# Preparation of the DRAM scratch that holds tokens sorted by expert for the MoE feed-forward

A Trainium2 kernel in Tile, reviewed for correctness before it was run.

## The reference

~~~python
import numpy as np
import jax
import jax.numpy as jnp
def _softmax(x, axis=-1):
    return jax.nn.softmax(x, axis=axis)
def _gelu(x):
    return jax.nn.gelu(x, approximate=True)
def _silu(x):
    return jax.nn.silu(x)
def _sigmoid(x):
    return jax.nn.sigmoid(x)
def _layernorm(x, axis=-1, eps=1e-05):
    m = jnp.mean(x, axis=axis, keepdims=True)
    v = jnp.var(x, axis=axis, keepdims=True)
    return (x - m) / jnp.sqrt(v + eps)
def _scatter_add(tgt, idx, src, axis=0):
    return tgt.at[idx].add(src)
def _segment_sum(src, seg, n):
    return jax.ops.segment_sum(src, seg, n)
kernel_name = 'mk_macaron_d1_jaxref_r4_27bbfe'
def setup_inputs(seed: int=0):
    np.random.seed(seed)
    _w = jnp.asarray
    def _L0_attn_setup():
        import jax, jax.numpy as jnp
        import numpy as np
        B, T, D = (1, 512, 512)
        H, DK, DV, M = (16, 64, 128, 64)
        KEY_DIM, VALUE_DIM = (H * DK, H * DV)
        EPS = 1e-05
        CLAMP_MIN, CLAMP_MAX = (-32.0, 32.0)
        XAVIER_GAIN = 2.0 ** (-2.5)
        def _chunk_abc(q, k, v, s):
            scale = q.shape[-1] ** (-0.5)
            z = jax.lax.cumlogsumexp(s, axis=2)
            g = jnp.exp(jnp.concatenate([z[:, :, :1], z[:, :, :-1]], axis=2) - z)
            p = jnp.exp(s - z)
            tfirst = lambda x: jnp.moveaxis(x, 2, 0)
            qT, kT, vT, pT, gT = map(tfirst, (q * scale, k, v, p, g))
            b, h = (q.shape[0], q.shape[1])
            hk0 = jnp.zeros((b, h, q.shape[-1], s.shape[-1]), q.dtype)
            def step_k(hk, x):
                q_t, k_t, p_t, g_t = x
                hk = hk * g_t[:, :, None, :] + k_t[..., None] * p_t[:, :, None, :]
                return (hk, jnp.einsum('bhk,bhkm->bhm', q_t, hk))
            _, okT = jax.lax.scan(step_k, hk0, (qT, kT, pT, gT))
            pvT = jax.nn.softmax(okT, axis=-1)
            hv0 = jnp.zeros((b, h, s.shape[-1], v.shape[-1]), q.dtype)
            def step_v(hv, x):
                pv_t, v_t, p_t, g_t = x
                hv = hv * g_t[..., None] + p_t[..., None] * v_t[:, :, None, :]
                return (hv, jnp.einsum('bhm,bhmv->bhv', pv_t, hv))
            _, ovT = jax.lax.scan(step_v, hv0, (pvT, vT, pT, gT))
            return jnp.moveaxis(ovT, 0, 2)
        key = jax.random.key(seed)
        ks = jax.random.split(key, 8)
        def w(k, fan_in, fan_out):
            std = XAVIER_GAIN * np.sqrt(2.0 / (fan_in + fan_out))
            return jax.random.normal(k, (fan_in, fan_out), jnp.float32) * std
        return {'hidden_states': jax.random.normal(ks[0], (B, T, D), jnp.float32), 'Wq': w(ks[1], D, KEY_DIM), 'Wk': w(ks[2], D, KEY_DIM), 'Wv': w(ks[3], D, VALUE_DIM), 'Wg': w(ks[4], D, VALUE_DIM), 'Ws': w(ks[5], D, H * M), 'Wo': w(ks[6], VALUE_DIM, D), 'g_norm_weight': jnp.ones((DV,), jnp.float32)}
    _L0_attn_in = _L0_attn_setup()
    def _L0_ffn_setup():
        import jax, jax.numpy as jnp
        import numpy as np
        DIM = 512
        HIDDEN = 2048
        NUM_EXPERTS = 2
        BATCH, SEQ = (4, 256)
        key = jax.random.key(seed)
        k1, k2, k3, k4 = jax.random.split(key, 4)
        x = jax.random.normal(k1, (BATCH, SEQ, DIM), dtype=jnp.float32)
        w_router = jax.random.normal(k2, (NUM_EXPERTS, DIM), dtype=jnp.float32) * (1.0 / np.sqrt(DIM))
        w_fc = jax.random.normal(k3, (NUM_EXPERTS, HIDDEN, DIM), dtype=jnp.float32) * (1.0 / np.sqrt(DIM))
        w_proj = jax.random.normal(k4, (NUM_EXPERTS, DIM, HIDDEN), dtype=jnp.float32) * (1.0 / np.sqrt(HIDDEN))
        return {'x': x, 'w_router': w_router, 'w_fc': w_fc, 'w_proj': w_proj}
    _L0_ffn_in = _L0_ffn_setup()
    _d = {'L0_attn_hidden_states': _L0_attn_in['hidden_states'], 'L0_attn_Wq': _L0_attn_in['Wq'], 'L0_attn_Wk': _L0_attn_in['Wk'], 'L0_attn_Wv': _L0_attn_in['Wv'], 'L0_attn_Wg': _L0_attn_in['Wg'], 'L0_attn_Ws': _L0_attn_in['Ws'], 'L0_attn_Wo': _L0_attn_in['Wo'], 'L0_attn_g_norm_weight': _L0_attn_in['g_norm_weight'], 'L0_ffn_w_router': _L0_ffn_in['w_router'], 'L0_ffn_w_fc': _L0_ffn_in['w_fc'], 'L0_ffn_w_proj': _L0_ffn_in['w_proj']}
    _x0 = _d['L0_attn_hidden_states']
    _d['L0_attn_hidden_states'] = jax.random.normal(jax.random.fold_in(jax.random.key(seed), 1), (2, 1024, 512), dtype=_x0.dtype)
    del _x0
    return _d
def reference(L0_attn_hidden_states, L0_attn_Wq, L0_attn_Wk, L0_attn_Wv, L0_attn_Wg, L0_attn_Ws, L0_attn_Wo, L0_attn_g_norm_weight, L0_ffn_w_router, L0_ffn_w_fc, L0_ffn_w_proj):
    def _L0_attn_ref(hidden_states, Wq, Wk, Wv, Wg, Ws, Wo, g_norm_weight):
        import jax, jax.numpy as jnp
        import numpy as np
        B, T, D = (1, 512, 512)
        H, DK, DV, M = (16, 64, 128, 64)
        KEY_DIM, VALUE_DIM = (H * DK, H * DV)
        EPS = 1e-05
        CLAMP_MIN, CLAMP_MAX = (-32.0, 32.0)
        XAVIER_GAIN = 2.0 ** (-2.5)
        def _chunk_abc(q, k, v, s):
            scale = q.shape[-1] ** (-0.5)
            z = jax.lax.cumlogsumexp(s, axis=2)
            g = jnp.exp(jnp.concatenate([z[:, :, :1], z[:, :, :-1]], axis=2) - z)
            p = jnp.exp(s - z)
            tfirst = lambda x: jnp.moveaxis(x, 2, 0)
            qT, kT, vT, pT, gT = map(tfirst, (q * scale, k, v, p, g))
            b, h = (q.shape[0], q.shape[1])
            hk0 = jnp.zeros((b, h, q.shape[-1], s.shape[-1]), q.dtype)
            def step_k(hk, x):
                q_t, k_t, p_t, g_t = x
                hk = hk * g_t[:, :, None, :] + k_t[..., None] * p_t[:, :, None, :]
                return (hk, jnp.einsum('bhk,bhkm->bhm', q_t, hk))
            _, okT = jax.lax.scan(step_k, hk0, (qT, kT, pT, gT))
            pvT = jax.nn.softmax(okT, axis=-1)
            hv0 = jnp.zeros((b, h, s.shape[-1], v.shape[-1]), q.dtype)
            def step_v(hv, x):
                pv_t, v_t, p_t, g_t = x
                hv = hv * g_t[..., None] + p_t[..., None] * v_t[:, :, None, :]
                return (hv, jnp.einsum('bhm,bhmv->bhv', pv_t, hv))
            _, ovT = jax.lax.scan(step_v, hv0, (pvT, vT, pT, gT))
            return jnp.moveaxis(ovT, 0, 2)
        b, t, _ = hidden_states.shape
        to_heads = lambda x, d: jnp.transpose(x.reshape(b, t, H, d), (0, 2, 1, 3))
        q = to_heads(hidden_states @ Wq, DK)
        k = to_heads(hidden_states @ Wk, DK)
        v = to_heads(hidden_states @ Wv, DV)
        s = jnp.clip(to_heads(hidden_states @ Ws, M), CLAMP_MIN, CLAMP_MAX)
        o = jnp.transpose(_chunk_abc(q, k, v, s), (0, 2, 1, 3))
        g = (hidden_states @ Wg).reshape(b, t, H, DV)
        o = o * jax.lax.rsqrt(jnp.mean(jnp.square(o), axis=-1, keepdims=True) + EPS) * g_norm_weight
        o = o * (g * jax.nn.sigmoid(g))
        return o.reshape(b, t, VALUE_DIM) @ Wo
    def _L0_ffn_ref(x, w_router, w_fc, w_proj):
        import jax, jax.numpy as jnp
        import numpy as np
        DIM = 512
        HIDDEN = 2048
        NUM_EXPERTS = 2
        BATCH, SEQ = (4, 256)
        bsz, seq, dim = x.shape
        num_experts = w_router.shape[0]
        x_flat = x.reshape(-1, dim)
        logits = x_flat @ w_router.T
        probs = jax.nn.softmax(logits, axis=-1)
        top_idx = jnp.argmax(probs, axis=-1)
        top_weight = jnp.take_along_axis(probs, top_idx[:, None], axis=1)[:, 0]
        h = jnp.einsum('nd,ehd->enh', x_flat, w_fc)
        a = jnp.square(jnp.where(h >= 0, h, 0.5 * h))
        expert_out = jnp.einsum('enh,edh->end', a, w_proj)
        mask = (top_idx[None, :] == jnp.arange(num_experts)[:, None]).astype(x.dtype)
        out = jnp.einsum('end,en->nd', expert_out, mask * top_weight[None, :])
        return out.reshape(bsz, seq, dim)
    x = L0_attn_hidden_states
    x = x + 0.5 * _L0_ffn_ref(_layernorm(x, axis=-1), L0_ffn_w_router, L0_ffn_w_fc, L0_ffn_w_proj)
    x = x + _L0_attn_ref(_layernorm(x, axis=-1), L0_attn_Wq, L0_attn_Wk, L0_attn_Wv, L0_attn_Wg, L0_attn_Ws, L0_attn_Wo, L0_attn_g_norm_weight)
    x = x + 0.5 * _L0_ffn_ref(_layernorm(x, axis=-1), L0_ffn_w_router, L0_ffn_w_fc, L0_ffn_w_proj)
    return x
_drawn_inputs = setup_inputs
def setup_inputs(seed=0):
    import zlib
    import numpy as np
    out = dict(_drawn_inputs(seed))
    spreads = {'L0_attn_g_norm_weight': (1.0, 0.6)}
    factors = {'L0_attn_Wq': 64.0,
     'L0_attn_Wk': 64.0,
     'L0_attn_Wv': 2.853,
     'L0_attn_Wg': 2.726,
     'L0_attn_Ws': 33.692}
    for name, (base, spread) in spreads.items():
        noise = np.random.default_rng([zlib.crc32(name.encode()), seed]).standard_normal(out[name].shape)
        drawn = base * np.exp(spread * noise) if base else spread * noise
        out[name] = jnp.asarray(drawn.astype(out[name].dtype))
    for name, factor in factors.items():
        out[name] = (out[name] * factor).astype(out[name].dtype)
    return out
~~~

## The kernel before

This version passed the check below.

~~~python
from contextlib import ExitStack
import concourse.bass as bass
import concourse.tile as tile
from concourse import mybir
from concourse.bass import ts
from concourse.masks import make_identity
from concourse._compat import with_exitstack
F32 = mybir.dt.float32
AF = mybir.ActivationFunctionType
ALU = mybir.AluOpType
AX = mybir.AxisListType
P = 128
B, T, D = 2, 1024, 512
NT = B * T // P
NBLK = B * T // 512
DC = D // P
NE, HID = 2, 2048
HQ = 512
NHQ = HID // HQ
H, DK, DV, M = 16, 64, 128, 64
HG = 4
NG = H // HG
NPR = HG // 2
NC = T // P
EPS = 1e-5
PASSES = (4, 4, 4, 2, 2, 1)
NPASS = len(PASSES)
STARTS = [P * sum(PASSES[:j]) for j in range(NPASS)]
NSLOT = P * sum(PASSES)
@with_exitstack
def tile_macaron(
    ctx: ExitStack,
    tc: tile.TileContext,
    x_in: bass.AP,
    w_fc: bass.AP,
    w_proj: bass.AP,
    w_router: bass.AP,
    w_q: bass.AP,
    w_ks: bass.AP,
    w_v: bass.AP,
    w_g: bass.AP,
    w_o: bass.AP,
    g_norm: bass.AP,
    out: bass.AP,
):
    nc = tc.nc
    PSUM = bass.MemoryType.PSUM
    const = ctx.enter_context(tc.tile_pool(name="const", bufs=1))
    xpool = ctx.enter_context(tc.tile_pool(name="xres", bufs=1))
    xtp = ctx.enter_context(tc.tile_pool(name="xnT", bufs=NBLK))
    wpool = ctx.enter_context(tc.tile_pool(name="weights", bufs=7))
    work = ctx.enter_context(tc.tile_pool(name="work", bufs=2))
    small = ctx.enter_context(tc.tile_pool(name="small", bufs=3))
    ps2 = ctx.enter_context(tc.tile_pool(name="ps2", bufs=2, space=PSUM))
    ps1 = ctx.enter_context(tc.tile_pool(name="ps1", bufs=1, space=PSUM))
    x = []
    for i in range(NT):
        xt = xpool.tile([P, D], F32, tag=f"x{i}", name=f"x{i}")
        nc.sync.dma_start(out=xt, in_=x_in[i])
        x.append(xt)
    ident = const.tile([P, P], F32, tag="ident", name="ident")
    make_identity(nc, ident)
    ones = const.tile([P, P], F32, tag="ones", name="ones")
    nc.gpsimd.memset(ones, 1.0)
    causal = const.tile([P, NPR, P], F32, tag="causal", name="causal")
    for h in range(NPR):
        nc.gpsimd.affine_select(
            out=causal[:, h, :],
            in_=ones,
            pattern=[[1, P]],
            compare_op=ALU.is_ge,
            fill=0.0,
            base=0,
            channel_multiplier=-1,
        )
    eps = const.tile([P, 1], F32, tag="eps", name="eps")
    nc.gpsimd.memset(eps, EPS)
    strict = const.tile([P, P], F32, tag="strict", name="strict")
    nc.gpsimd.tensor_tensor(strict, causal[:, 0, :], ident, ALU.subtract)
    wr = const.tile([P, DC, NE], F32, tag="wr", name="wr")
    nc.sync.dma_start(out=wr.rearrange("p c e -> p (c e)"), in_=w_router)
    wdif = const.tile([P, DC], F32, tag="wdif", name="wdif")
    nc.vector.tensor_tensor(wdif, wr[:, :, 0], wr[:, :, 1], ALU.subtract)
    wd = const.tile([P, D], F32, tag="wd", name="wd")
    wdp = ps1.tile([P, D], F32, tag="st", name="wdp")
    for dc in range(DC):
        dg = small.tile([P, P], F32, tag="dg", name=f"dg{dc}", bufs=2)
        nc.vector.tensor_scalar(dg, ident, wdif[:, dc : dc + 1], None, ALU.mult)
        nc.tensor.matmul(wdp[:, ts(dc, P)], lhsT=ones, rhs=dg, start=True, stop=True)
    nc.scalar.copy(wd, wdp)
    toki = const.tile([P, NT], mybir.dt.int32, tag="toki", name="toki")
    nc.gpsimd.iota(toki, pattern=[[P, NT]], base=0, channel_multiplier=1)
    tokid = const.tile([P, NT], F32, tag="tokid", name="tokid")
    nc.gpsimd.tensor_copy(tokid, toki)
    tili = const.tile([P, NT], mybir.dt.int32, tag="tili", name="tili")
    nc.gpsimd.iota(tili, pattern=[[P, NT]], base=0, channel_multiplier=0)
    tile0 = const.tile([P, NT], F32, tag="tile0", name="tile0")
    nc.gpsimd.tensor_copy(tile0, tili)
    zero16 = const.tile([P, NT], F32, tag="zero16", name="zero16")
    nc.gpsimd.memset(zero16, 0.0)
    caps = const.tile([P, NPASS], F32, tag="caps", name="caps")
    starts = const.tile([P, NPASS], F32, tag="starts", name="starts")
    for j in range(NPASS):
        nc.gpsimd.memset(caps[:, j : j + 1], float(PASSES[j] * P))
        nc.gpsimd.memset(starts[:, j : j + 1], float(STARTS[j]))
    gn = const.tile([P, 1], F32, tag="gn", name="gn")
    nc.sync.dma_start(out=gn, in_=g_norm)
    gnh = const.tile([P, 1], F32, tag="gnh", name="gnh")
    nc.vector.tensor_scalar(gnh, gn, 0.5, None, ALU.mult)
    sk_st, sv_st = [], []
    for b in range(B):
        sk = const.tile([P, NPR, 2 * M], F32, tag=f"sk{b}", name=f"sk{b}")
        sv = const.tile([P, NPR, 2 * DV], F32, tag=f"sv{b}", name=f"sv{b}")
        nc.gpsimd.memset(sk, 0.0)
        nc.gpsimd.memset(sv, 0.0)
        sk_st.append(sk)
        sv_st.append(sv)
    xs = tc.dram_tile([NSLOT, D], F32, name="xs")
    ys = tc.dram_tile([NSLOT, D], F32, name="ys")
    blank = work.tile([P, D], F32, tag="sq", name="blank")
    nc.gpsimd.memset(blank, 0.0)
    for j in range(NSLOT // P):
        nc.sync.dma_start(out=xs[ts(j, P), :], in_=blank)
    def load_w(src, name):
        t = wpool.tile([P, src.shape[1]], F32, tag="w", name=name)
        nc.sync.dma_start(out=t, in_=src)
        return t
    def norm_stats(blk, ph):
        mv = small.tile([P, 4, 2], F32, tag="mv", name=f"mv{ph}_{blk}")
        for j in range(4):
            st = small.tile([P, 6], F32, tag="bnst", name=f"bnst{ph}_{blk}_{j}")
            nc.vector.bn_stats(st, x[blk * 4 + j])
            nc.vector.bn_aggr(mv[:, j, :], st)
        rstd = small.tile([P, 4], F32, tag="rstd", name=f"rstd{ph}_{blk}")
        nc.scalar.activation(rstd, mv[:, :, 1], AF.Sqrt, bias=eps)
        nc.vector.reciprocal(rstd, rstd)
        return mv, rstd
    def layernorm_T(blk, ph):
        mv, rstd = norm_stats(blk, ph)
        xT = xtp.tile([P, DC, 512], F32, tag="xnT", name=f"xnT{ph}_{blk}")
        for j in range(4):
            xn = work.tile([P, D], F32, tag="og", name=f"xn{ph}_{blk}_{j}")
            nc.vector.tensor_scalar(
                xn, x[blk * 4 + j], mv[:, j, 0:1], rstd[:, j : j + 1],
                ALU.subtract, ALU.mult,
            )
            tp = ps1.tile([P, DC, P], F32, tag="tr", name=f"lt{ph}_{blk}_{j}")
            for dc in range(DC):
                nc.tensor.transpose(tp[:, dc, :], xn[:, ts(dc, P)], ident)
            nc.scalar.copy(xT[:, :, ts(j, P)], tp)
        return xT
    A_TAGS = ("kET", "v", "sg", "msk")
    OP_TAGS = ((ps2, "at"), (ps2, "at"), (ps1, "ok"), (ps1, "ov"))
    def route(ph, dl):
        def t(shape, nm, dt=F32, bufs=1):
            return small.tile(shape, dt, tag=nm, name=f"{nm}{ph}", bufs=bufs)
        V = nc.vector
        e1 = t([P, NT], "e1")
        V.tensor_scalar(e1, dl, 0.0, None, ALU.is_lt)
        rp = ps1.tile([P, 2, NT], F32, tag="st", name=f"rp{ph}")
        nc.tensor.matmul(rp[:, 0, :], lhsT=strict, rhs=e1, start=True, stop=True)
        nc.tensor.matmul(rp[:, 1, :], lhsT=ones, rhs=e1, start=True, stop=True)
        mw = t([P, NT], "mw", bufs=2)
        V.scalar_tensor_tensor(mw, dl, -1.0, dl, ALU.mult, ALU.min)
        nc.scalar.activation(mw, mw, AF.Exp)
        cnt = t([P, 2, NT], "cnt")
        V.tensor_copy(cnt, rp)
        run = t([P, NT], "run")
        V.tensor_tensor_scan(run, cnt[:, 1, :], zero16, 0.0, ALU.add, ALU.add)
        R = t([P, 2, NT], "R")
        V.tensor_tensor(R[:, 1, :], run, cnt[:, 1, :], ALU.subtract)
        V.tensor_tensor(R[:, 1, :], R[:, 1, :], cnt[:, 0, :], ALU.add)
        V.tensor_tensor(R[:, 0, :], tokid, R[:, 1, :], ALU.subtract)
        k0 = t([P, 1], "k0")
        lt = t([P, NT], "lt")
        V.tensor_scalar(lt, tile0, run[:, NT - 1 : NT], float(NT * P), ALU.add, ALU.is_lt)
        V.tensor_reduce(k0, lt, AX.X, ALU.add)
        tk = t([P, NPASS], "tk")
        for j, size in enumerate(PASSES):
            V.tensor_scalar(tk[:, j : j + 1], k0, float(size), None, ALU.is_ge)
            if j + 1 < NPASS:
                V.scalar_tensor_tensor(
                    k0, tk[:, j : j + 1], -float(size), k0, ALU.mult, ALU.add
                )
        fl = t([P, NPASS], "fl", mybir.dt.int32, bufs=2)
        V.tensor_scalar(fl, tk, -1.0, 1.0, ALU.mult, ALU.add)
        own = t([P, 2, NPASS], "own")
        skip = t([P, 2, NPASS], "skip")
        first = t([P, 2, NPASS], "first")
        V.tensor_tensor(skip[:, 1, :], tk, caps, ALU.mult)
        V.tensor_tensor(skip[:, 0, :], caps, skip[:, 1, :], ALU.subtract)
        V.tensor_tensor_scan(own[:, 0, :], skip[:, 1, :], zero16[:, 0:NPASS], 0.0, ALU.add, ALU.add)
        V.tensor_tensor(first[:, 0, :], own[:, 0, :], skip[:, 1, :], ALU.subtract)
        V.tensor_tensor(first[:, 1, :], starts, first[:, 0, :], ALU.subtract)
        sl = t([P, 2, NT], "sl")
        for e in range(NE):
            cmp = t([P, NT, NPASS], "cmp", bufs=2)
            V.tensor_tensor(
                cmp, R[:, e, :].unsqueeze(2).to_broadcast([P, NT, NPASS]),
                first[:, e : e + 1, :].to_broadcast([P, NT, NPASS]), ALU.is_ge,
            )
            V.tensor_tensor(
                cmp, cmp, skip[:, e : e + 1, :].to_broadcast([P, NT, NPASS]), ALU.mult
            )
            V.tensor_reduce(sl[:, e, :].unsqueeze(2), cmp, AX.X, ALU.add)
        V.tensor_tensor(sl, sl, R, ALU.add)
        V.tensor_tensor(sl[:, 1, :], sl[:, 1, :], sl[:, 0, :], ALU.subtract)
        V.tensor_tensor(sl[:, 1, :], sl[:, 1, :], e1, ALU.mult)
        pos = t([P, NT], "pos", mybir.dt.int32, bufs=2)
        V.tensor_tensor(pos, sl[:, 0, :], sl[:, 1, :], ALU.add)
        V.tensor_scalar(mw, mw, 2.0, 2.0, ALU.mult, ALU.add)
        V.reciprocal(mw, mw)
        return pos, mw, fl
    def ffn(ph):
        dl = small.tile([P, NT], F32, tag="dl", name=f"dl{ph}", bufs=2)
        xg = []
        for blk in range(NBLK):
            mv, rstd = norm_stats(blk, ph)
            g = xtp.tile([P, 4, D], F32, tag="xnT", name=f"xg{ph}_{blk}")
            for j in range(4):
                i = blk * 4 + j
                nc.vector.tensor_scalar(
                    g[:, j, :], x[i], mv[:, j, 0:1], rstd[:, j : j + 1],
                    ALU.subtract, ALU.mult,
                )
                prod = work.tile([P, D], F32, tag="oT", name=f"pr{ph}_{i}")
                nc.vector.scalar_tensor_tensor(
                    prod, g[:, j, :], 1.0, wd, ALU.mult, ALU.mult,
                    accum_out=dl[:, i : i + 1],
                )
            xg.append(g)
        pos, mw, fl = route(ph, dl)
        for i in range(NT):
            nc.gpsimd.indirect_dma_start(
                out=xs[:, :],
                out_offset=bass.IndirectOffsetOnAxis(ap=pos[:, i : i + 1], axis=0),
                in_=xg[i // 4][:, i % 4, :],
                in_offset=None,
            )
        ex = [nc.sync.value_load(fl[0:1, j : j + 1], min_val=0, max_val=1) for j in range(NPASS)]
        def load_tokens(ps):
            raw = []
            for j in range(PASSES[ps]):
                r = work.tile([P, D], F32, tag=("og", "oT")[j % 2], name=f"xs{ph}_{ps}_{j}")
                s0 = STARTS[ps] + j * P
                nc.sync.dma_start(out=r, in_=xs[s0 : s0 + P, :])
                raw.append(r)
            return raw
        def transpose_tokens(ps, raw):
            n = PASSES[ps] * P
            xT = xtp.tile([P, DC, n], F32, tag="xnT", name=f"xsT{ph}_{ps}")
            for j, r in enumerate(raw):
                tp = ps1.tile([P, DC, P], F32, tag="tr", name=f"lt{ph}_{ps}_{j}")
                for dc in range(DC):
                    nc.tensor.transpose(tp[:, dc, :], r[:, ts(dc, P)], ident)
                nc.scalar.copy(xT[:, :, ts(j, P)], tp)
            return xT
        def load_expert(src, e, ck, name):
            t = wpool.tile([P, src.shape[2]], F32, tag="w", name=name)
            nc.sync.dma_start(
                out=t, in_=src[bass.ds(e * NHQ + ck, 1), :, :].rearrange("o p f -> p (o f)")
            )
            return t
        def hidden(ps, ck, xT, wfc):
            n = PASSES[ps] * P
            a = []
            for hc in range(HQ // P):
                nm = f"{ph}_{ps}_{ck}_{hc}"
                hp = ps2.tile([P, n], F32, tag="pj", name=f"hp{nm}")
                for dc in range(DC):
                    nc.tensor.matmul(
                        hp,
                        lhsT=wfc[:, dc * HQ + hc * P : dc * HQ + (hc + 1) * P],
                        rhs=xT[:, dc, :],
                        start=(dc == 0), stop=(dc == DC - 1),
                    )
                r = work.tile([P, n], F32, tag="th", name=f"r{nm}")
                nc.scalar.activation(r, hp, AF.Relu, scale=0.5)
                t = work.tile([P, n], F32, tag="sq", name=f"t{nm}")
                nc.vector.scalar_tensor_tensor(t, hp, 0.5, r, ALU.mult, ALU.add)
                at = work.tile([P, n], F32, tag=A_TAGS[hc], name=f"a{nm}", bufs=3)
                nc.scalar.activation(at, t, AF.Square)
                a.append(at)
            return a
        def project(ps, ck, a, wp, ops):
            for j in range(PASSES[ps]):
                if ck == 0:
                    pool, tag = OP_TAGS[j]
                    ops.append(pool.tile([P, D], F32, tag=tag, name=f"op{ph}_{ps}_{j}"))
                for hc in range(HQ // P):
                    nc.tensor.matmul(
                        ops[j], lhsT=a[hc][:, ts(j, P)], rhs=wp[:, ts(hc, D)],
                        start=(ck == 0 and hc == 0), stop=(ck == NHQ - 1 and hc == HQ // P - 1),
                    )
                if ck == NHQ - 1:
                    y = work.tile([P, D], F32, tag=("og", "oT")[j % 2], name=f"y{ph}_{ps}_{j}")
                    if j % 2:
                        nc.vector.tensor_copy(y, ops[j])
                    else:
                        nc.scalar.copy(y, ops[j])
                    s0 = STARTS[ps] + j * P
                    nc.scalar.dma_start(out=ys[s0 : s0 + P, :], in_=y)
        raw = load_tokens(0)
        xT = transpose_tokens(0, raw)
        pending = None
        for ps in range(NPASS):
            ops = []
            for ck in range(NHQ):
                wfc = load_expert(w_fc, ex[ps], ck, f"wfc{ph}_{ps}_{ck}")
                wp = load_expert(w_proj, ex[ps], ck, f"wp{ph}_{ps}_{ck}")
                if ck == 1 and ps + 1 < NPASS:
                    raw = load_tokens(ps + 1)
                a = hidden(ps, ck, xT, wfc)
                if ck == NHQ - 1 and ps + 1 < NPASS:
                    nxt = transpose_tokens(ps + 1, raw)
                if pending is not None:
                    project(*pending)
                pending = (ps, ck, a, wp, ops)
            xT = nxt
        project(*pending)
        return pos, mw
    def gather(ph, i, pos, mw):
        y = work.tile([P, D], F32, tag=A_TAGS[i % 4], name=f"yg{ph}_{i}", bufs=3)
        nc.gpsimd.indirect_dma_start(
            out=y, out_offset=None, in_=ys[:, :],
            in_offset=bass.IndirectOffsetOnAxis(ap=pos[:, i : i + 1], axis=0),
        )
        nc.vector.scalar_tensor_tensor(x[i], y, mw[:, i : i + 1], x[i], ALU.mult, ALU.add)
    class Unit:
        pass
    def attention(ph, routed):
        xT = []
        for blk in range(NBLK):
            for j in range(4):
                gather(ph, blk * 4 + j, *routed)
            xT.append(layernorm_T(blk, ph))
        weights = {}
        def group_weights(g):
            if g not in weights:
                wq = wpool.tile([P, DC * HG * DK], F32, tag="wq", name=f"wq{g}", bufs=2)
                nc.sync.dma_start(out=wq, in_=w_q[g])
                weights[g] = (
                    load_w(w_ks[g], f"wks{g}"), wq, load_w(w_v[g], f"wv{g}"),
                    load_w(w_g[g], f"wg{g}"), load_w(w_o[g], f"wo{g}"),
                )
            return weights[g]
        def project_tokens(u, w, name):
            pj = ps2.tile([P, 512], F32, tag="pj", name=f"{name}{u.nm}")
            for dc in range(DC):
                nc.tensor.matmul(
                    pj, lhsT=xT[u.blk][:, dc, ts(u.c % 4, P)], rhs=w[:, ts(dc, 512)],
                    start=(dc == 0), stop=(dc == DC - 1),
                )
            return pj
        def keys_slots(u):
            pj = project_tokens(u, u.wks, "pks")
            u.k = work.tile([P, HG * DK], F32, tag="k", name=f"k{u.nm}")
            nc.scalar.copy(u.k, pj[:, 0 : HG * DK])
            u.E = work.tile([P, HG * M], F32, tag="E", name=f"E{u.nm}", bufs=3)
            nc.vector.tensor_scalar(u.E, pj[:, HG * DK :], -32.0, 32.0, ALU.max, ALU.min)
            nc.scalar.activation(u.E, u.E, AF.Exp)
        def values(u):
            pj = project_tokens(u, u.wv, "pv")
            u.v = work.tile([P, HG * DV], F32, tag="v", name=f"v{u.nm}", bufs=3)
            nc.scalar.copy(u.v, pj)
        def gates(u):
            pj = project_tokens(u, u.wg, "pg")
            th = work.tile([P, HG * DV], F32, tag="th", name=f"th{u.nm}")
            nc.scalar.activation(th, pj, AF.Tanh, scale=0.5)
            u.sg = work.tile([P, HG * DV], F32, tag="sg", name=f"sg{u.nm}", bufs=3)
            nc.vector.scalar_tensor_tensor(u.sg, th, 1.0, pj, ALU.add, ALU.mult)
        def queries(u, prev):
            if u.c % 4:
                u.qT = prev.qT
                return
            u.qT = work.tile([P, NPR, 512], F32, tag="qT", name=f"qT{u.nm}")
            for pr in range(NPR):
                pj = ps2.tile([P, 512], F32, tag="pj", name=f"pq{u.nm}_{pr}")
                for dc in range(DC):
                    c0 = dc * HG * DK + pr * P
                    nc.tensor.matmul(
                        pj, lhsT=u.wq[:, c0 : c0 + P], rhs=xT[u.blk][:, dc, :],
                        start=(dc == 0), stop=(dc == DC - 1),
                    )
                nc.scalar.mul(u.qT[:, pr, :], pj, DK ** -0.5)
        def transpose_keys_slots(u):
            tp = ps1.tile([P, 2 * NPR, P], F32, tag="tr", name=f"tk{u.nm}")
            for pr in range(NPR):
                nc.tensor.transpose(tp[:, pr, :], u.k[:, ts(pr, P)], ident)
                nc.tensor.transpose(tp[:, NPR + pr, :], u.E[:, ts(pr, P)], ident)
            u.kET = work.tile([P, 2 * NPR, P], F32, tag="kET", name=f"kET{u.nm}", bufs=3)
            nc.scalar.copy(u.kET, tp)
        def masked_products(u, name, lT, rT):
            m = work.tile([P, HG, P], F32, tag="msk", name=f"{name}{u.nm}", bufs=3)
            for j in range(2):
                r = slice(j * 64, (j + 1) * 64)
                pp = ps2.tile([P, NPR, P], F32, tag="at", name=f"{name}p{u.nm}_{j}")
                for pr in range(NPR):
                    nc.tensor.matmul(
                        pp[:, pr, :], lhsT=lT[r, pr, :], rhs=rT[r, pr, :],
                        start=True, stop=True,
                    )
                nc.vector.tensor_tensor(m[:, ts(j, NPR), :], pp, causal[:, 0:NPR, :], ALU.mult)
            return m
        def scores(u):
            u.A = masked_products(
                u, "A", u.kET[:, 0:NPR, :], u.qT[:, :, ts(u.c % 4, P)]
            )
        def running_sum(u, prev):
            if u.c == 1:
                u.acc = prev.E
            elif u.c > 1:
                u.acc = work.tile([P, HG * M], F32, tag="acc", name=f"acc{u.nm}")
                nc.gpsimd.tensor_tensor(u.acc, prev.acc, prev.E, ALU.add)
            cp = ps1.tile([P, HG * M], F32, tag="st", name=f"cp{u.nm}")
            nc.tensor.matmul(cp, lhsT=causal[:, 0, :], rhs=u.E, start=True, stop=(u.c == 0))
            if u.c:
                nc.tensor.matmul(cp, lhsT=ones, rhs=u.acc, start=False, stop=True)
            u.rC = work.tile([P, HG, M], F32, tag="rC", name=f"rC{u.nm}")
            nc.vector.reciprocal(u.rC, cp.rearrange("p (h m) -> p h m", h=HG))
        def slot_scores(u):
            op = ps1.tile([P, HG, M], F32, tag="ok", name=f"ok{u.nm}")
            for pr in range(NPR):
                if u.c:
                    nc.tensor.matmul(
                        op[:, 2 * pr : 2 * pr + 2, :].rearrange("p h m -> p (h m)"),
                        lhsT=u.qT[:, pr, ts(u.c % 4, P)], rhs=sk_st[u.b][:, pr, :],
                        start=True, stop=False,
                    )
                for h in (2 * pr, 2 * pr + 1):
                    nc.tensor.matmul(
                        op[:, h, :], lhsT=u.A[:, h % 2 * NPR + pr, :], rhs=u.E[:, ts(h, M)],
                        start=(u.c == 0), stop=(u.c == 0 or h % 2 == 1),
                    )
            s = work.tile([P, HG, M], F32, tag="e", name=f"e{u.nm}")
            nc.vector.tensor_tensor(s, op, u.rC, ALU.mult)
            mx = small.tile([P, HG, 1], F32, tag="mx", name=f"mx{u.nm}")
            nc.vector.tensor_reduce(mx, s, AX.X, ALU.max)
            nc.vector.tensor_tensor(s, s, mx.to_broadcast([P, HG, M]), ALU.subtract)
            nc.scalar.activation(s, s, AF.Exp)
            u.rs = small.tile([P, HG, 1], F32, tag="rs", name=f"rs{u.nm}")
            nc.vector.tensor_reduce(u.rs, s, AX.X, ALU.add)
            nc.vector.reciprocal(u.rs, u.rs)
            nc.vector.tensor_tensor(s, s, u.rC, ALU.mult)
            u.u = s
        def update_key_state(u):
            if u.c == NC - 1:
                return
            sp = ps1.tile([P, NPR, 2 * M], F32, tag="st", name=f"skp{u.nm}")
            for pr in range(NPR):
                nc.tensor.matmul(
                    sp[:, pr, :], lhsT=u.k[:, ts(pr, P)], rhs=u.E[:, ts(pr, P)],
                    start=True, stop=True,
                )
            for j in range(2):
                r, m = slice(j * DK, (j + 1) * DK), ts(j, M)
                st = sk_st[u.b][r, :, m]
                if u.c == 0:
                    nc.vector.tensor_copy(st, sp[r, :, m])
                else:
                    nc.vector.tensor_tensor(st, sp[r, :, m], st, ALU.add)
        def transpose_u(u):
            tp = ps1.tile([P, NPR, P], F32, tag="tr", name=f"tu{u.nm}")
            for pr in range(NPR):
                nc.tensor.transpose(
                    tp[:, pr, :], u.u[:, 2 * pr : 2 * pr + 2, :].rearrange("p h m -> p (h m)"), ident
                )
            u.uT = work.tile([P, NPR, P], F32, tag="uT", name=f"uT{u.nm}")
            nc.scalar.copy(u.uT, tp)
        def slot_weights(u):
            u.Bm = masked_products(u, "B", u.kET[:, NPR:, :], u.uT)
        def outputs(u):
            op = ps1.tile([P, HG, DV], F32, tag="ov", name=f"ov{u.nm}")
            for pr in range(NPR):
                if u.c:
                    nc.tensor.matmul(
                        op[:, 2 * pr : 2 * pr + 2, :].rearrange("p h v -> p (h v)"),
                        lhsT=u.uT[:, pr, :], rhs=sv_st[u.b][:, pr, :],
                        start=True, stop=False,
                    )
                for h in (2 * pr, 2 * pr + 1):
                    nc.tensor.matmul(
                        op[:, h, :], lhsT=u.Bm[:, h % 2 * NPR + pr, :], rhs=u.v[:, ts(h, DV)],
                        start=(u.c == 0), stop=(u.c == 0 or h % 2 == 1),
                    )
            sq = work.tile([P, HG, DV], F32, tag="sq", name=f"sq{u.nm}")
            nc.scalar.activation(sq, op, AF.Square)
            ms = small.tile([P, HG, 1], F32, tag="ms", name=f"ms{u.nm}")
            nc.vector.tensor_reduce(ms, sq, AX.X, ALU.add)
            nc.vector.tensor_tensor(ms, ms, u.rs, ALU.mult)
            nc.vector.tensor_tensor(ms, ms, u.rs, ALU.mult)
            nc.scalar.activation(ms, ms, AF.Sqrt, bias=eps, scale=1.0 / DV)
            nc.vector.reciprocal(ms, ms)
            nc.vector.tensor_tensor(ms, ms, u.rs, ALU.mult)
            sg = u.sg.rearrange("p (h v) -> p h v", h=HG)
            nc.gpsimd.tensor_tensor(sg, sg, ms.to_broadcast([P, HG, DV]), ALU.mult)
            u.og = work.tile([P, HG, DV], F32, tag="og", name=f"og{u.nm}")
            nc.vector.tensor_tensor(u.og, op, sg, ALU.mult)
        def update_value_state(u):
            if u.c == NC - 1:
                return
            sp = ps1.tile([P, NPR, 2 * DV], F32, tag="st", name=f"svp{u.nm}")
            for pr in range(NPR):
                nc.tensor.matmul(
                    sp[:, pr, :], lhsT=u.E[:, ts(pr, P)], rhs=u.v[:, ts(pr, 2 * DV)],
                    start=True, stop=True,
                )
            for j in range(2):
                r, v = slice(j * M, (j + 1) * M), ts(j, DV)
                st = sv_st[u.b][r, :, v]
                if u.c == 0:
                    nc.vector.tensor_copy(st, sp[r, :, v])
                else:
                    nc.vector.tensor_tensor(st, sp[r, :, v], st, ALU.add)
        def transpose_out(u):
            tp = ps1.tile([P, HG, P], F32, tag="tr", name=f"to{u.nm}")
            for h in range(HG):
                nc.tensor.transpose(tp[:, h, :], u.og[:, h, :], ident)
            u.oT = work.tile([P, HG, P], F32, tag="oT", name=f"oT{u.nm}")
            nc.scalar.activation(u.oT, tp, AF.Copy, scale=gnh)
        def project_out(u):
            pj = ps2.tile([P, D], F32, tag="pj", name=f"po{u.nm}")
            for h in range(HG):
                nc.tensor.matmul(
                    pj, lhsT=u.oT[:, h, :], rhs=u.wo[:, ts(h, D)],
                    start=(h == 0), stop=(h == HG - 1),
                )
            nc.vector.tensor_tensor(x[u.i], pj, x[u.i], ALU.add)
        units = []
        for g in range(NG):
            for b in range(B):
                for c in range(NC):
                    u = Unit()
                    u.g, u.b, u.c = g, b, c
                    u.i = b * NC + c
                    u.blk = u.i // 4
                    u.nm = f"_{g}_{u.i}"
                    units.append(u)
        n = len(units)
        for i in range(n + 2):
            cur = units[i] if i < n else None
            mid = units[i - 1] if 1 <= i <= n else None
            old = units[i - 2] if i >= 2 else None
            if mid:
                slot_scores(mid)
            if cur:
                cur.wks, cur.wq, cur.wv, cur.wg, cur.wo = group_weights(cur.g)
                keys_slots(cur)
            if old:
                transpose_out(old)
            if cur:
                values(cur)
            if old:
                project_out(old)
            if mid:
                transpose_u(mid)
                update_key_state(mid)
            if cur:
                gates(cur)
                transpose_keys_slots(cur)
                queries(cur, mid)
            if mid:
                slot_weights(mid)
            if cur:
                running_sum(cur, mid)
                scores(cur)
            if mid:
                outputs(mid)
                update_value_state(mid)
    routed = ffn(0)
    attention(1, routed)
    routed = ffn(2)
    for i in range(NT):
        gather(3, i, *routed)
        nc.sync.dma_start(out=out[i], in_=x[i])
def kernel(**inputs):
    import numpy as np
    import concourse.bacc as bacc
    from concourse.bass_utils import run_bass_kernel_spmd
    a = {k.removeprefix("L0_"): np.asarray(v) for k, v in inputs.items()}
    def columns(w, per):
        return w.reshape(DC, P, -1, per).transpose(2, 1, 0, 3)
    fc = a["ffn_w_fc"].reshape(NE, NHQ, HQ, DC, P).transpose(0, 1, 4, 3, 2)
    proj = a["ffn_w_proj"].reshape(NE, D, NHQ, HQ // P, P).transpose(0, 2, 4, 3, 1)
    ks = np.concatenate(
        [columns(a["attn_Wk"], HG * DK), columns(a["attn_Ws"], HG * M)], axis=3
    )
    laid = {
        "x": a["attn_hidden_states"].reshape(NT, P, D),
        "w_fc": fc.reshape(NE * NHQ, P, DC * HQ),
        "w_proj": proj.reshape(NE * NHQ, P, HQ // P * D),
        "w_router": a["ffn_w_router"].reshape(NE, DC, P).transpose(2, 1, 0).reshape(P, DC * NE),
        "w_q": columns(a["attn_Wq"], HG * DK).reshape(NG, P, -1),
        "w_ks": ks.reshape(NG, P, -1),
        "w_v": columns(a["attn_Wv"], HG * DV).reshape(NG, P, -1),
        "w_g": columns(a["attn_Wg"], HG * DV).reshape(NG, P, -1),
        "w_o": a["attn_Wo"].reshape(NG, HG, DV, D).transpose(0, 2, 1, 3).reshape(NG, P, -1),
        "g_norm": a["attn_g_norm_weight"].reshape(P, 1),
    }
    nc = bacc.Bacc("TRN2", target_bir_lowering=False, num_devices=1)
    arrays, args = {}, []
    for name, v in laid.items():
        v = np.ascontiguousarray(v)
        arrays[f"in_{name}_dram"] = v
        args.append(
            nc.dram_tensor(f"in_{name}_dram", v.shape, mybir.dt.from_np(v.dtype), kind="ExternalInput").ap()
        )
    args.append(nc.dram_tensor("out_0_dram", (NT, P, D), F32, kind="ExternalOutput").ap())
    with tile.TileContext(nc) as tc:
        tile_macaron(tc, *args)
    r = run_bass_kernel_spmd(nc, [arrays], core_ids=[0])
    return r.results[0]["out_0_dram"].reshape(B, T, D)
~~~

## The change

Each feed-forward normalises the tokens, scatters them into the DRAM scratch `xs` grouped by their chosen expert, runs six passes of fixed size over it with one expert per pass, and gathers the results from `ys`. The version drops the stores that blanked `xs` at the start of the kernel. The scatter then supplies the contents of `xs`, and 17 DMAs leave the sync queue's start-up.

~~~diff
--- before.py
+++ after.py
@@ -119,9 +119,9 @@
     ys = tc.dram_tile([NSLOT, D], F32, name="ys")
     blank = work.tile([P, D], F32, tag="sq", name="blank")
     nc.gpsimd.memset(blank, 0.0)
     for j in range(NSLOT // P):
-        nc.sync.dma_start(out=xs[ts(j, P), :], in_=blank)
+        pass
     def load_w(src, name):
         t = wpool.tile([P, src.shape[1]], F32, tag="w", name=name)
         nc.sync.dma_start(out=t, in_=src)
         return t
~~~

## The check

The check is the build for the chip, then a run in the instruction-level simulator with its race detector on. The run must end, and the outputs must be finite and agree with the reference within bounds. The ways it can end:

A. it passes
B. a data race: two accesses to the same memory (SBUF, PSUM or DRAM) that nothing orders, a PSUM bank conflict among them
C. a semaphore race: a wait that different increments can meet, or an increment or clear that is not ordered with a wait and can change what the wait sees
D. deadlock or hang: instructions wait on each other for ever, whether the build finds the cycle, the simulator stops, or the run times out
E. NaN or inf turns up in an output or on the way
F. wrong values: finite, but they differ from the reference by more than the check allows
G. a read of memory that was never written or still holds another tile's data, or an access out of bounds
H. the build refuses the kernel: no space, an operand or instruction that the hardware rules do not allow, or a check of the builder such as low-precision accumulation
I. the chip stops the program with an error

## The review, before the run

The edit removes only the 17 stores `nc.sync.dma_start(out=xs[ts(j, P), :], in_=blank)`. The question is whether anything depended on those zeros.

**Who writes `xs` now.** The only writers left are the 16 `indirect_dma_start(out=xs[:, :], ...)` calls in `ffn`. Each writes 128 rows, so a feed-forward writes 2048 distinct rows. `PASSES = (4, 4, 4, 2, 2, 1)` sums to 17, so `NSLOT` is 2176. In the first feed-forward exactly 128 rows have never been written by anything.

**Who reads `xs`.** `load_tokens` runs for every pass and reads whole tiles with `in_=xs[s0 : s0 + P, :]`. Over six passes it reads all 2176 rows, whatever the routing. No count or mask limits it to filled rows.

**Worked example.** Take 1000 tokens for expert 0.
- `lt` tests 128·i + 1048 < 2048, which holds for i = 0..7, so `k0` is 8 and expert 0 owns passes 0 and 1 (slots 0..1023). Rows 1000..1023 are unwritten.
- Expert 1 owns passes 2 to 5, which is 1152 slots for 1048 tokens, so 104 rows of the last tile are unwritten.
- The gaps always total 128 rows. They sit in tiles shared with real tokens, unless the counts divide by 128 and one whole tile is empty.

**What the holes do.** Never-written memory is NaN in the simulator.
- The load puts NaN in some partitions of `r`. `nc.tensor.transpose(tp[:, dc, :], r[:, ts(dc, P)], ident)` contracts over those partitions.
- As a product with the identity, NaN·0 is NaN, so the real tokens of that tile are spoiled too. They then pass through `hidden`, `project`, `ys` and `gather` into `x`.
- If the transpose is modelled as pure movement, NaN stays in the pad columns of `xT`. It still goes through the matmuls, the Relu, the `scalar_tensor_tensor`, the Square and the copy to `ys`. `gather` skips those rows because `pos` names only real tokens, so the output might stay finite, but NaN has still turned up on the way.

The second feed-forward does not rescue this, because the first reads the holes before it.

**Checked and safe.**
- Ordering: the scatters declare the whole of `xs` as output, so Tile orders `load_tokens` after them. For the scatters, removing the earlier writers removes only write-after-write edges.
- In the second feed-forward, the scatter against the first one's loads is tracked on the same tile, as before.
- `ys`: `project` writes all 17 tiles before any gather, so it never needed blanking.
- `blank` is still written by the memset and now has no reader. Its slot under tag `sq` is released after the memset, so no slot wait becomes unsatisfiable.
- Indices: `pos` is unchanged and stays below 2176. `fl` and `value_load` bounds are unchanged.
- PSUM banks: `ps2` has tags `pj` and `at` with two buffers each (4 banks). `ps1` has `st`, `tr`, `ok` and `ov` (4 banks). The total of 8 is unchanged.
- SBUF size, dtypes and attention code are untouched. Nothing in the edit gives the build a reason to refuse.

**Least trusted place:** `load_tokens` reading the pad rows of `xs`. The remaining doubt is how the fault is reported: as a non-finite value in an instruction or output, or as a read of unwritten DRAM. A pass needs DRAM scratch that happens to start finite, or NaN confined to the pad columns with no check on the way.

A 12%, B 1%, C 0.5%, D 1%, E 53%, F 2%, G 29%, H 1%, I 0.5%

Forecast: E

## The result

The version produced NaN or inf.

~~~text
NonfiniteError: xs_182 has 24064 nan elements, 36.71875%
~~~

## Why

The removed line is `nc.sync.dma_start(out=xs[ts(j, P), :], in_=blank)`. Its loop body is now `pass`. `blank` is still filled by `nc.gpsimd.memset(blank, 0.0)`, but nothing reads it.

After the change, only the scatters in `ffn` write `xs`. `NSLOT` is 17 · 128 = 2176 rows. One feed-forward scatters 2048 tokens, one row each, so 128 rows are unwritten when the first feed-forward reads.

`load_tokens` reads every row all the same. It loads `in_=xs[s0 : s0 + P, :]` for each of the 17 tiles, with no count of filled rows. The simulator fills never-written memory with NaN, so those rows are NaN.

The message agrees in its numbers. 24064 elements are 36.71875% of 65536, which is 128 × 512, one [P, D] tile. 24064 / 512 is 47, so 47 whole rows out of 128 are NaN, and 47/128 is exactly 36.71875%.

The routing arithmetic explains a partly empty tile.
- `lt` tests `tile0` + (count of expert 1) < 2048, that is 128·i < n0. So `k0` is the number of tiles needed for the n0 tokens of expert 0, rounded up.
- The greedy loop over `PASSES` reaches every `k0` from 0 to 16. Expert 0 therefore gets 128·`k0` slots and leaves at most 127 empty, at the end of its last pass.
- Expert 1 has the rest of the 128 holes, at the end of its own last pass.

If one expert's last tile has 47 holes, the other's has 81. So n0 mod 128 is 81 if the reported tile is expert 0's, and 47 if it is expert 1's.

The name points to the same place. The DRAM tile is declared with `name="xs"`. The SBUF tiles of `load_tokens` are named `f"xs{ph}_{ps}_{j}"`, which does not give the form `xs_182`. The likeliest reading is that the check stopped on the source of a `load_tokens` DMA, before that tile was transposed. The first feed-forward reads all 17 tiles, so it meets the holes first.

**Repair.** None is shown beyond the version before, which passed with the 17 stores. Restoring that one line is the smallest repair the evidence supports. It gives each pad row a defined finite value ahead of the read, so it removes the cause rather than hiding the report.

A narrower form stores `blank` only into the last tile of each of the six passes, because holes can lie only there. That is six stores instead of 17 (not run).

The `blank` tile and its memset are the source of the stores and do nothing alone. `ys` needs no blanking, since `project` writes all 17 tiles before any gather. The attention code plays no part.

**Not settled.** The meaning of the suffix 182, the pass and tile that were read, and which expert left the 47 holes. It is also not shown whether the NaN would have reached the final output, because the run stopped earlier.

## On a chip

Possibly. The pad rows would hold whatever bytes the DRAM scratch had, and by the code each token is its own row or column in `hidden` and `project`, and `gather` reads only real rows, so finite leftovers should not reach the output. NaN or inf bit patterns could spoil real tokens of the same tile if the fp32 transpose multiplies by the identity, as the Trainium skill's "TensorE: Matmul & The Clock Gate" describes it (`in.T @ identity`); no chip run is shown, and nothing shown says what fresh DRAM holds.

## The review in hindsight

The forecast was right. The deciding step was setting the writers of `xs` against its readers in rows: 2048 scattered rows against 2176 read, with "No count or mask limits it to filled rows." Joined with the NaN fill, that fixed the cause before any run. The worked example with 24 and 104 holes has the same shape as the 47 that were found.

The one weak spot is where the NaN would be seen. The review spent its argument on the transpose and the later matmuls, and left it open whether NaN would be noticed there. The message's 65536-element `xs` operand suggests that the check fired on the loaded rows themselves, so neither model of the transpose was needed. The 29% on G came from doubt over how an unwritten DRAM read is reported; here it was reported as NaN.

## What to carry to other kernels

When a change removes an initial fill of a scratch buffer, count the elements the remaining writers cover and compare that with what every reader takes, padding included. Here the scatter, whose destinations depend on run-time routing, covers one row per token, 2048 in all, while the fixed-size passes read the whole capacity of 2176. Padding whose results are thrown away still needs a defined finite value, because the check can stop at the read itself.
